# A change to a kernel

A Trainium2 kernel in Tile. Each change is traced through the code before it is run; then its result is given, and at the end why.

## The inputs

From the reference program:

~~~python
kernel_name = 'mk_decoder_preln_d1_seqx_r8_2b5367'
~~~

The reference program's inputs, by name, type and shape:

~~~text
x: float32 [16, 64, 512]
ctx_4096: float32 [16, 64, 512]
mask_1x1xSxS2_ff0: float32 [1, 1, 64, 64]
L0_xattn_Wq: float32 [4096, 512]
L0_xattn_Wk: float32 [1024, 512]
L0_xattn_Wv: float32 [1024, 512]
L0_xattn_Wo: float32 [512, 4096]
L0_xattn_q_norm_w: float32 [128]
L0_xattn_k_norm_w: float32 [128]
L0_ffn_gate_w: float32 [16, 512]
L0_ffn_bias: float32 [16]
L0_ffn_Wg: float32 [16, 256, 512]
L0_ffn_Wu: float32 [16, 256, 512]
L0_ffn_Wd: float32 [16, 512, 256]
L0_ffn_Sg: float32 [256, 512]
L0_ffn_Su: float32 [256, 512]
L0_ffn_Sd: float32 [512, 256]
~~~

## The kernel

This version passes the check below.

~~~python
from contextlib import ExitStack
import concourse.bass as bass
import concourse.tile as tile
from concourse import mybir
from concourse._compat import with_exitstack
from concourse.masks import make_identity, make_upper_triangular
F32 = mybir.dt.float32
I32 = mybir.dt.int32
AF = mybir.ActivationFunctionType
ALU = mybir.AluOpType
AX = mybir.AxisListType
P = 128
N, C, L = 16, 64, 512
NT = N * C // P
DC = L // P
KVH, GRP, HD = 8, 4, 128
E, FI = 16, 256
TOPK = 4
LH = L // 2
LE = 8
GE = 4
EPS = 1e-5
RB = NT
NB = 47
SURE = 32
WB = 4
ROUND = float(3 << 22)
@with_exitstack
def decoder_layer(
    ctx: ExitStack,
    tc: tile.TileContext,
    x: bass.AP,
    ctxt: bass.AP,
    mask: bass.AP,
    wq: bass.AP,
    wk: bass.AP,
    wv: bass.AP,
    wo: bass.AP,
    qw: bass.AP,
    kw: bass.AP,
    gate: bass.AP,
    bias: bass.AP,
    wg: bass.AP,
    wu: bass.AP,
    wd: bass.AP,
    sg: bass.AP,
    su: bass.AP,
    sd: bass.AP,
    halves: bass.AP,
    blocks: bass.AP,
    before: bass.AP,
    out: bass.AP,
):
    nc = tc.nc
    V, S, T, G = nc.vector, nc.scalar, nc.tensor, nc.gpsimd
    const = ctx.enter_context(tc.tile_pool(name="const", bufs=1))
    keep = ctx.enter_context(tc.tile_pool(name="keep", bufs=1))
    small = ctx.enter_context(tc.tile_pool(name="small", bufs=4))
    wqp = ctx.enter_context(tc.tile_pool(name="wqp", bufs=2))
    heads = ExitStack()
    kvp = heads.enter_context(tc.tile_pool(name="kvp", bufs=1))
    psum = ctx.enter_context(tc.tile_pool(name="psum", bufs=3, space=bass.MemoryType.PSUM))
    def bank(tag, bufs):
        return psum.tile([P, 512], F32, tag=tag, name=tag, bufs=bufs)
    def mm_bank():
        return bank("mm", 2)
    def tr_bank():
        return bank("tr", 2)
    def sc_bank():
        return bank("sc", 4)
    xnT = keep.tile([P, DC, NT * P], F32, tag="xnT", name="xnT")
    acc = keep.tile([P, NT, L], F32, tag="acc", name="acc")
    kT = kvp.tile([P, KVH, NT * P], F32, tag="kT", name="kT")
    v = kvp.tile([P, NT, KVH * HD], F32, tag="v", name="v")
    dram = ctx.enter_context(tc.tile_pool(name="dram", bufs=1, space=bass.MemoryType.DRAM))
    rows_d = dram.tile([NT * P + P, L], F32, tag="rows", name="rows_d")
    p1 = ExitStack()
    one = p1.enter_context(tc.tile_pool(name="one", bufs=1))
    two = p1.enter_context(tc.tile_pool(name="two", bufs=2))
    xs = one.tile([P, N, LH], F32, tag="xs", name="xs")
    xf = one.tile([P, N * LH], F32, tag="xn", name="xf")
    xn = xf.rearrange("p (n l) -> p n l", n=N)
    xg = xf.rearrange("p (g n e) -> p g n e", n=N, e=LE)
    wk_sb = one.tile([P, DC, KVH * HD], F32, tag="wk", name="wk_sb")
    wv_sb = one.tile([P, DC, KVH * HD], F32, tag="wv", name="wv_sb")
    ctx_tiles = {}
    def load_ctx(i):
        ct = two.tile([P, DC, P], F32, tag="ctx", name="ct")
        nc.sync.dma_start(ct, ctxt[i])
        ctx_tiles[i] = ct
    load_ctx(0)
    for h in range(2):
        cols = slice(h * 512, (h + 1) * 512)
        nc.sync.dma_start(wk_sb[:, :, cols], wk[:, :, cols])
    for q in range(4):
        for h in range(2):
            S.dma_start(
                xs[h * C : (h + 1) * C, 4 * q : 4 * q + 4, :],
                x[4 * q : 4 * q + 4, :, h * LH : (h + 1) * LH].rearrange("n c l -> c n l"),
            )
    load_ctx(1)
    for h in range(2):
        cols = slice(h * 512, (h + 1) * 512)
        nc.sync.dma_start(wv_sb[:, :, cols], wv[:, :, cols])
    ident = const.tile([P, P], F32, tag="ident", name="ident")
    make_identity(nc, ident)
    halves_sb = const.tile([P, P], F32, tag="halves", name="halves_sb")
    G.dma_start(halves_sb, halves)
    blocks_sb = const.tile([P, P], F32, tag="blocks", name="blocks_sb")
    G.dma_start(blocks_sb, blocks)
    before_sb = const.tile([P, E, E], F32, tag="before", name="before_sb")
    G.dma_start(before_sb, before.partition_broadcast(P))
    mask_sb = const.tile([P, C], F32, tag="mask", name="mask_sb")
    for h in range(2):
        G.dma_start(mask_sb[h * C : (h + 1) * C, :], mask)
    qw_sb = const.tile([P, 1], F32, tag="qw", name="qw_sb")
    G.dma_start(qw_sb, qw)
    kw_sb = const.tile([P, 1], F32, tag="kw", name="kw_sb")
    G.dma_start(kw_sb, kw)
    kqw_sb = const.tile([P, 1], F32, tag="kqw", name="kqw_sb")
    V.tensor_mul(kqw_sb, kw_sb, qw_sb)
    gate_sb = const.tile([P, DC, E], F32, tag="gate", name="gate_sb")
    G.dma_start(gate_sb, gate)
    bias_sb = const.tile([P, E], F32, tag="bias", name="bias_sb")
    G.dma_start(bias_sb, bias.partition_broadcast(P))
    eps_sb = const.tile([P, 1], F32, tag="eps", name="eps_sb")
    V.memset(eps_sb, EPS)
    heps_sb = const.tile([P, 1], F32, tag="heps", name="heps_sb")
    V.memset(heps_sb, HD * EPS)
    wq_tiles = {}
    def load_wq(g):
        w = wqp.tile([P, DC, GRP * HD], F32, tag="wq", name="wq_sb")
        nc.sync.dma_start(w, wq[g])
        wq_tiles[g] = w
    def split_norm(dst_of, src):
        st = small.tile([P, N, 6], F32, tag="st", name="st", bufs=1)
        mv = small.tile([P, N, 2], F32, tag="mv", name="mv", bufs=1)
        for n in range(N):
            V.bn_stats(st[:, n, :], src[:, n, :])
            V.bn_aggr(mv[:, n, :], st[:, n, :])
        mh = small.tile([P, N], F32, tag="mh", name="mh", bufs=1)
        V.tensor_copy(mh, mv[:, :, 0])
        pm = tr_bank()
        T.matmul(pm[:, :N], halves_sb, mh, start=True, stop=True)
        mean = small.tile([P, N], F32, tag="mean", name="mean", bufs=1)
        V.tensor_copy(mean, pm[:, :N])
        dev = small.tile([P, N], F32, tag="dev", name="dev", bufs=1)
        V.tensor_sub(dev, mh, mean)
        V.tensor_mul(dev, dev, dev)
        V.tensor_add(dev, dev, mv[:, :, 1])
        pv = tr_bank()
        T.matmul(pv[:, :N], halves_sb, dev, start=True, stop=True)
        std = small.tile([P, N], F32, tag="std", name="std", bufs=1)
        S.activation(std, pv[:, :N], AF.Sqrt, bias=eps_sb)
        rstd = small.tile([P, N], F32, tag="rstd", name="rstd", bufs=1)
        V.reciprocal(rstd, std)
        for n in range(N):
            dst = dst_of(n)
            row = src[:, n, :]
            if len(dst.shape) == 3:
                row = row.rearrange("p (g e) -> p g e", e=LE)
            V.tensor_scalar(
                dst, row, mean[:, n : n + 1], rstd[:, n : n + 1], ALU.subtract, ALU.mult
            )
    def keys_values(i):
        ct = ctx_tiles.pop(i)
        if i + 2 < NT:
            load_ctx(i + 2)
        kraw = two.tile([P, KVH, HD], F32, tag="kraw", name="kraw")
        ss = small.tile([P, KVH], F32, tag="ss", name="ss")
        for h in range(2):
            kp = mm_bank()
            for d in range(DC):
                T.matmul(
                    kp, ct[:, d, :], wk_sb[:, d, h * 512 : (h + 1) * 512],
                    start=(d == 0), stop=(d == DC - 1),
                )
            kh = kraw[:, 4 * h : 4 * h + 4, :]
            S.activation(kh.rearrange("p h d -> p (h d)"), kp, AF.Square)
            V.tensor_reduce(ss[:, 4 * h : 4 * h + 4], kh, AX.X, ALU.add)
            V.tensor_copy(kh.rearrange("p h d -> p (h d)"), kp)
        for h in range(2):
            vp = mm_bank()
            for d in range(DC):
                T.matmul(
                    vp, ct[:, d, :], wv_sb[:, d, h * 512 : (h + 1) * 512],
                    start=(d == 0), stop=(d == DC - 1),
                )
            S.copy(v[:, i, h * 512 : (h + 1) * 512], vp)
        rk = small.tile([P, KVH], F32, tag="rk", name="rk")
        S.activation(rk, ss, AF.Sqrt, bias=eps_sb, scale=1.0 / HD)
        V.reciprocal(rk, rk)
        V.tensor_mul(kraw, kraw, rk.unsqueeze(2).to_broadcast([P, KVH, HD]))
        for h in range(2):
            tp = tr_bank()
            for j in range(4):
                T.transpose(tp[:, j * P : (j + 1) * P], kraw[:, 4 * h + j, :], ident)
            S.activation(
                kT[:, 4 * h : 4 * h + 4, i * P : (i + 1) * P],
                tp.rearrange("p (j t) -> p j t", j=4), AF.Copy, scale=kqw_sb,
            )
    def batch_attention(q):
        g0 = q * GE * LE
        def group(g, rows=slice(0, P)):
            return xf[rows, (q * GE + g) * P : (q * GE + g + 1) * P]
        qp = tr_bank()
        for g in range(GE):
            T.transpose(qp[:, g * P : (g + 1) * P], group(g), ident)
        qt = two.tile([P, GE, P], F32, tag="qt1", name="qt1")
        S.copy(qt.rearrange("p g c -> p (g c)"), qp)
        probs = []
        for h in range(2):
            hs = slice(h * C, (h + 1) * C)
            sp = sc_bank()
            for g in range(GE):
                T.matmul(
                    sp[:, g * P : (g + 1) * P], group(g, hs), group(g, hs),
                    start=True, stop=True,
                )
            pr = two.tile([P, GE, P], F32, tag="pr", name="pr", bufs=3)
            V.scalar_tensor_tensor(
                pr, sp.rearrange("p (g m) -> p g m", g=GE), C**-0.5,
                blocks_sb.unsqueeze(1).to_broadcast([P, GE, P]), ALU.mult, ALU.add,
            )
            nm = small.tile([P, GE], F32, tag="nm", name="nm")
            V.tensor_reduce(nm, pr, AX.X, ALU.max, negate=True)
            rs = small.tile([P, GE], F32, tag="rs", name="rs")
            for g in range(GE):
                S.activation(
                    pr[:, g, :], pr[:, g, :], AF.Exp, bias=nm[:, g : g + 1],
                    accum_out=rs[:, g : g + 1],
                )
            V.reciprocal(rs, rs)
            V.tensor_mul(pr, pr, rs.unsqueeze(2).to_broadcast([P, GE, P]))
            probs.append(pr)
        mp = sc_bank()
        for h in range(2):
            tp = tr_bank()
            for g in range(GE):
                T.transpose(tp[:, g * P : (g + 1) * P], probs[h][:, g, :], ident)
            pt = two.tile([P, GE, P], F32, tag="pt1", name="pt1")
            S.copy(pt.rearrange("p g n -> p (g n)"), tp)
            for g in range(GE):
                T.matmul(
                    mp[h * C : (h + 1) * C, g * P : (g + 1) * P],
                    qt[:, g, h * C : (h + 1) * C], pt[:, g, :], start=True, stop=True,
                )
        xv = xs[:, :, g0 : g0 + GE * LE].rearrange("p n (g e) -> p g n e", e=LE)
        V.tensor_add(xv, mp.rearrange("p (g n e) -> p g n e", g=GE, e=LE), xv)
    keys_values(0)
    split_norm(lambda n: xg[:, :, n, :], xs)
    for n in range(N):
        xv = xs[:, n, :].rearrange("p (g e) -> p g e", e=LE)
        G.tensor_add(xv, xv, xg[:, :, n, :])
    keys_values(1)
    for i in range(4):
        batch_attention(2 * i)
        keys_values(i + 2)
        batch_attention(2 * i + 1)
    for h2 in range(2):
        for h in range(2):
            G.dma_start(
                acc[h2 * C : (h2 + 1) * C, :, h * LH : (h + 1) * LH],
                xs[h * C : (h + 1) * C, :, :].rearrange("c (i b) l -> c i b l", b=2)[:, :, h2, :],
            )
    split_norm(lambda n: xn[:, n, :], xs)
    load_wq(0)
    load_wq(1)
    keys_values(6)
    keys_values(7)
    for n0 in range(0, N, 4):
        for k in range(2):
            tp = tr_bank()
            for j in range(4):
                T.transpose(tp[:, j * P : (j + 1) * P], xn[:, n0 + j, k * P : (k + 1) * P], ident)
            for h in range(2):
                src = tp.rearrange("p (j h c) -> p j h c", j=4, h=2)[:, :, h, :]
                dst = xnT[:, 2 * h + k, n0 * C : (n0 + 4) * C].rearrange("p (j c) -> p j c", j=4)
                if h == 0:
                    V.tensor_copy(dst, src)
                else:
                    S.copy(dst, src)
    p1.close()
    work = heads.enter_context(tc.tile_pool(name="work", bufs=2))
    shared = ctx.enter_context(tc.tile_pool(name="shared", bufs=1, side="right"))
    route = ctx.enter_context(tc.tile_pool(name="route", bufs=1, side="right"))
    wo_tiles = {}
    def load_wo(g):
        w = work.tile([P, GRP, L], F32, tag="wo", name="wo_sb")
        nc.sync.dma_start(w, wo[g])
        wo_tiles[g] = w
    qk_tiles = {}
    def queries(g, u):
        th = u // 2
        if u % 2 == 0:
            qk = work.tile([P, 8, 5 * C], F32, tag="qk", name="qk", bufs=3)
            G.tensor_copy(
                qk[:, :, 2 * C : 3 * C],
                kT[:, g, th * 512 : (th + 1) * 512].rearrange("p (b k) -> p b k", k=C),
            )
            qk_tiles[g, th] = qk
        qk, w = qk_tiles[g, th], wq_tiles[g]
        for h in (2 * (u % 2), 2 * (u % 2) + 1):
            qp = mm_bank()
            for d in range(DC):
                T.matmul(
                    qp, w[:, d, h * HD : (h + 1) * HD], xnT[:, d, th * 512 : (th + 1) * 512],
                    start=(d == 0), stop=(d == DC - 1),
                )
            c0 = (h + h // 2) * C
            S.copy(qk[:, :, c0 : c0 + C], qp.rearrange("p (b q) -> p b q", q=C))
    def softmaxed(g, u):
        qk = qk_tiles[g, u // 2]
        pr = work.tile([P, 8, C], F32, tag="prob", name="prob")
        by_pair = pr.rearrange("p (j h b) k -> p j b h k", j=2, h=2)
        for j in range(2):
            ss = small.tile([P, 2, 2], F32, tag="qss", name="qss")
            sps = []
            for b in range(2):
                at = qk[:, 4 * (u % 2) + 2 * j + b, :]
                sp = sc_bank()
                T.matmul(sp[:, : 3 * C], at[:, : 2 * C], at[:, : 3 * C], start=True, stop=True)
                T.matmul(sp[:, 3 * C : 6 * C], at[:, 3 * C :], at[:, 2 * C :], start=True, stop=True)
                for hp in range(2):
                    own = sp[:, hp * 4 * C : hp * 4 * C + 2 * C]
                    V.scalar_tensor_tensor(
                        own, own, 1.0, ident, ALU.mult, ALU.mult, accum_out=ss[:, b, hp : hp + 1]
                    )
                sps.append(sp)
            S.activation(ss, ss, AF.Ln, bias=heps_sb)
            S.activation(ss, ss, AF.Exp, scale=-0.5)
            for b in range(2):
                V.tensor_tensor(
                    by_pair[:, j, b], sps[b][:, 2 * C : 4 * C].rearrange("p (h k) -> p h k", h=2),
                    ss[:, b, :].unsqueeze(2).to_broadcast([P, 2, C]), ALU.mult,
                )
        V.tensor_add(pr, pr, mask_sb.unsqueeze(1).to_broadcast([P, 8, C]))
        mx = small.tile([P, 8], F32, tag="mx", name="mx")
        V.tensor_reduce(mx, pr, AX.X, ALU.max)
        V.tensor_sub(pr, pr, mx.unsqueeze(2).to_broadcast([P, 8, C]))
        S.activation(pr, pr, AF.Exp)
        sm = small.tile([P, 8], F32, tag="sm", name="sm")
        V.tensor_reduce(sm, pr, AX.X, ALU.add)
        V.reciprocal(sm, sm)
        V.tensor_mul(pr, pr, sm.unsqueeze(2).to_broadcast([P, 8, C]))
        return pr
    def attended(g, u, pr):
        tp = tr_bank()
        for a in range(4):
            T.transpose(
                tp[:, a * P : (a + 1) * P], pr[:, 2 * a : 2 * a + 2, :], ident
            )
        pt = work.tile([P, 2, 2 * P], F32, tag="pt", name="pt")
        S.copy(pt.rearrange("p j t -> p (j t)"), tp)
        at = work.tile([P, 2 * GRP, P], F32, tag="at", name="at")
        pv = [sc_bank() for _ in range(2)]
        for j in range(2):
            for b in range(2):
                rows = slice(b * C, (b + 1) * C)
                T.matmul(
                    pv[b][:, j * 256 : (j + 1) * 256],
                    v[rows, 2 * u + j, g * HD : (g + 1) * HD], pt[rows, j, :],
                    start=True, stop=True,
                )
        V.tensor_copy(at[:, :, :C], pv[0].rearrange("p (a q) -> p a q", a=2 * GRP))
        S.copy(at[:, :, C:], pv[1].rearrange("p (a q) -> p a q", a=2 * GRP))
        return at
    def projected(g, u, at):
        w = wo_tiles[g]
        for j in range(2):
            i = 2 * u + j
            op = mm_bank()
            for h in range(GRP):
                T.matmul(
                    op, at[:, j * GRP + h, :], w[:, h, :], start=(h == 0), stop=(h == GRP - 1)
                )
            V.tensor_add(acc[:, i, :], op, acc[:, i, :])
    def normed_tile(i):
        st = small.tile([P, 6], F32, tag="st3", name="st3")
        mv = small.tile([P, 2], F32, tag="mv3", name="mv3")
        V.bn_stats(st, acc[:, i, :])
        V.bn_aggr(mv, st)
        rs = small.tile([P, 1], F32, tag="rs3", name="rs3")
        S.activation(rs, mv[:, 1:2], AF.Sqrt, bias=eps_sb)
        V.reciprocal(rs, rs)
        xm = route.tile([P, L], F32, tag="xm", name="xm", bufs=2)
        V.tensor_scalar(xm, acc[:, i, :], mv[:, 0:1], rs, ALU.subtract, ALU.mult)
        tp = tr_bank()
        for d in range(DC):
            T.transpose(tp[:, d * P : (d + 1) * P], xm[:, d * P : (d + 1) * P], ident)
        S.copy(xnT[:, :, i * P : (i + 1) * P], tp.rearrange("p (d t) -> p d t", d=DC))
        nc.sync.dma_start(rows_d[i * P : (i + 1) * P, :], xm)
    zero_sb = route.tile([P, L], F32, tag="xm", name="zero_sb", bufs=2)
    G.memset(zero_sb, 0.0)
    G.dma_start(rows_d[NT * P :, :], zero_sb)
    ones_sb = route.tile([P, P], F32, tag="ones", name="ones_sb")
    G.memset(ones_sb, 1.0)
    tri_sb = route.tile([P, P], F32, tag="tri", name="tri_sb")
    make_upper_triangular(nc, tri_sb, diag=False)
    iota_sb = route.tile([P, P], F32, tag="iota", name="iota_sb")
    G.iota(iota_sb, [[1, P]], channel_multiplier=0, allow_small_or_imprecise_dtypes=True)
    region_sb = route.tile([P, E], F32, tag="region", name="region_sb")
    G.iota(region_sb, [[NT * P, E]], channel_multiplier=0, allow_small_or_imprecise_dtypes=True)
    choice_sb = route.tile([P, TOPK, E], F32, tag="choice", name="choice_sb")
    G.iota(choice_sb, [[1, TOPK], [0, E]], channel_multiplier=0, allow_small_or_imprecise_dtypes=True)
    token_sb = route.tile([P, NT], F32, tag="token", name="token_sb")
    G.iota(token_sb, [[P, NT]], base=-NT * P, channel_multiplier=1, allow_small_or_imprecise_dtypes=True)
    part_i = route.tile([P, 1], I32, tag="parti", name="part_i")
    G.iota(part_i, [[0, 1]], channel_multiplier=1)
    owner_i = route.tile([P, 1], I32, tag="owneri", name="owner_i")
    V.tensor_single_scalar(owner_i, part_i, 3, ALU.logical_shift_right)
    first_i = route.tile([P, 1], I32, tag="firsti", name="first_i")
    V.tensor_single_scalar(first_i, part_i, RB - 1, ALU.bitwise_and)
    owner_sb = route.tile([P, 1], F32, tag="owner", name="owner_sb")
    V.tensor_copy(owner_sb, owner_i)
    first_sb = route.tile([P, 1], F32, tag="first", name="first_sb")
    V.tensor_copy(first_sb, first_i)
    V.tensor_scalar_mul(first_sb, first_sb, float(P))
    pad_sb = route.tile([P, 1], F32, tag="pad", name="pad_sb")
    V.tensor_copy(pad_sb, part_i)
    V.tensor_scalar_add(pad_sb, pad_sb, float(NT * P))
    taken = route.tile([P, NT + 1, E], F32, tag="taken", name="taken")
    V.memset(taken[:, 0, :], 0.0)
    def routed(i):
        lp = tr_bank()
        for d in range(DC):
            T.matmul(
                lp[:, :E], xnT[:, d, i * P : (i + 1) * P], gate_sb[:, d, :],
                start=(d == 0), stop=(d == DC - 1),
            )
        sc = route.tile([P, E], F32, tag="rsc", name="rsc", bufs=2)
        S.activation(sc, lp[:, :E], AF.Sigmoid)
        V.tensor_add(sc, sc, bias_sb)
        other = sc.unsqueeze(1).to_broadcast([P, E, E])
        own = sc.unsqueeze(2).to_broadcast([P, E, E])
        gt = route.tile([P, E, E], F32, tag="gt", name="gt", bufs=1)
        eq = route.tile([P, E, E], F32, tag="eq", name="eq", bufs=1)
        rank = route.tile([P, E], F32, tag="rank", name="rank", bufs=2)
        V.tensor_tensor(gt, other, own, ALU.is_gt)
        V.tensor_tensor(eq, other, own, ALU.is_equal)
        V.tensor_mul(eq, eq, before_sb)
        V.tensor_add(gt, gt, eq)
        V.tensor_reduce(rank, gt, AX.X, ALU.add)
        sel = route.tile([P, E], F32, tag="sel", name="sel", bufs=2)
        V.tensor_single_scalar(sel, rank, TOPK - 0.5, ALU.is_lt)
        cw = route.tile([P, E], F32, tag="cw", name="cw", bufs=2)
        den = route.tile([P, 1], F32, tag="den", name="den", bufs=2)
        V.tensor_mul(cw, sel, sc)
        V.tensor_reduce(den, cw, AX.X, ALU.add)
        V.tensor_scalar_add(den, den, 1e-20)
        V.reciprocal(den, den)
        V.tensor_scalar_mul(cw, cw, den)
        V.tensor_add(taken[:, i + 1, :], taken[:, i, :], sel)
        pp = tr_bank()
        T.matmul(pp[:, :E], ones_sb, taken[:, i, :], start=True, stop=False)
        T.matmul(pp[:, :E], tri_sb, sel, start=False, stop=True)
        slot = route.tile([P, E], F32, tag="slot", name="slot", bufs=2)
        V.tensor_add(slot, pp[:, :E], region_sb)
        oh = route.tile([P, TOPK, E], F32, tag="oh", name="oh", bufs=2)
        V.tensor_tensor(oh, rank.unsqueeze(1).to_broadcast([P, TOPK, E]), choice_sb, ALU.is_equal)
        pick = route.tile([P, 2, TOPK, E], F32, tag="pick", name="pick", bufs=2)
        V.tensor_mul(pick[:, 0], oh, slot.unsqueeze(1).to_broadcast([P, TOPK, E]))
        V.tensor_mul(pick[:, 1], oh, cw.unsqueeze(1).to_broadcast([P, TOPK, E]))
        got = route.tile([P, 2, TOPK], F32, tag="got", name="got", bufs=2)
        V.tensor_reduce(got, pick, AX.X, ALU.add)
        col = route.tile([P, TOPK], F32, tag="col", name="col", bufs=2)
        V.tensor_scalar(col, got[:, 0], 1.0 / P, (P - 1) / (2.0 * P), ALU.mult, ALU.subtract)
        V.tensor_scalar(col, col, ROUND, ROUND, ALU.add, ALU.subtract)
        row = route.tile([P, TOPK], F32, tag="row", name="row", bufs=2)
        V.scalar_tensor_tensor(row, col, -float(P), got[:, 0], ALU.mult, ALU.add)
        val = route.tile([P, TOPK], F32, tag="val", name="val", bufs=2)
        V.tensor_scalar(val, row, -1.0, token_sb[:, i : i + 1], ALU.mult, ALU.add)
        for k in range(TOPK):
            at_col = route.tile([P, P], F32, tag="atcol", name="at_col", bufs=4)
            V.tensor_scalar(at_col, iota_sb, col[:, k : k + 1], None, ALU.is_equal)
            at_row = route.tile([P, 2, P], F32, tag="atrow", name="at_row", bufs=4)
            V.tensor_scalar(
                at_row[:, 0], iota_sb, row[:, k : k + 1], val[:, k : k + 1], ALU.is_equal, ALU.mult
            )
            V.tensor_scalar(
                at_row[:, 1], iota_sb, row[:, k : k + 1], got[:, 1, k : k + 1], ALU.is_equal, ALU.mult
            )
            first, last = i == 0 and k == 0, i == NT - 1 and k == TOPK - 1
            T.matmul(
                table[:, : 2 * P], at_col, at_row.rearrange("p s t -> p (s t)"), start=first, stop=last
            )
    shared_w = {}
    def load_shared():
        sw1 = wqp.tile([P, 2, DC, FI], F32, tag="wq", name="sw1")
        sw2 = wqp.tile([P, FI // P, L], F32, tag="wq", name="sw2")
        nc.sync.dma_start(sw1[:, 0], sg)
        nc.sync.dma_start(sw1[:, 1], su)
        nc.sync.dma_start(sw2, sd)
        shared_w[1], shared_w[2] = sw1, sw2
    def shared_hidden(th):
        z = shared.tile([P, FI // P, 512], F32, tag="sz", name="sz", bufs=1)
        sw1 = shared_w[1]
        for ic in range(FI // P):
            ps = [sc_bank() for _ in range(2)]
            for s in range(2):
                for d in range(DC):
                    T.matmul(
                        ps[s], sw1[:, s, d, ic * P : (ic + 1) * P],
                        xnT[:, d, th * 512 : (th + 1) * 512],
                        start=(d == 0), stop=(d == DC - 1),
                    )
            si = shared.tile([P, 512], F32, tag="ssi", name="ssi", bufs=2)
            S.activation(si, ps[0], AF.Silu)
            V.tensor_mul(z[:, ic, :], ps[1], si)
        return z
    def shared_out(th, z, j, queue):
        sw2 = shared_w[2]
        op = mm_bank()
        for ic in range(FI // P):
            T.matmul(
                op, z[:, ic, j * P : (j + 1) * P], sw2[:, ic, :],
                start=(ic == 0), stop=(ic == FI // P - 1),
            )
        i = th * 4 + j
        V.tensor_add(acc[:, i, :], op, acc[:, i, :])
        queue.dma_start(out[i * P : (i + 1) * P, :], acc[:, i, :])
    def shared_half(th, queue):
        z = shared_hidden(th)
        for j in range(4):
            shared_out(th, z, j, queue)
    load_wo(0)
    for u in range(NT // 2):
        queries(0, u)
    late = None
    for g in range(KVH):
        if g + 2 < KVH:
            load_wq(g + 2)
        if g + 1 < KVH:
            load_wo(g + 1)
        else:
            load_shared()
            table = sc_bank()
        for u in range(NT // 2):
            pr = softmaxed(g, u)
            if late is not None:
                projected(*late)
                if late[0] == KVH - 1:
                    for i in (2 * late[1], 2 * late[1] + 1):
                        normed_tile(i)
                        routed(i)
            if g + 1 < KVH:
                queries(g + 1, u)
            late = (g, u, attended(g, u, pr))
    projected(*late)
    for i in (NT - 2, NT - 1):
        normed_tile(i)
    for i in (NT - 2, NT - 1):
        routed(i)
    totals = route.tile([P, E, RB], F32, tag="totals", name="totals")
    V.tensor_copy(totals, taken[:, NT, :].unsqueeze(2).to_broadcast([P, E, RB]))
    np_ = tr_bank()
    T.matmul(np_[:, 0:1], totals.rearrange("p e r -> p (e r)"), ones_sb[:, 0:1], start=True, stop=True)
    used = route.tile([P, 1], F32, tag="used", name="used")
    V.tensor_tensor(used, np_[:, 0:1], first_sb, ALU.is_gt)
    jp = tr_bank()
    T.matmul(jp[:, 0:1], tri_sb, used, start=True, stop=True)
    place = route.tile([P, 1], F32, tag="place", name="place")
    V.tensor_copy(place, jp[:, 0:1])
    chosen = route.tile([P, NB + 1], F32, tag="chosen", name="chosen")
    V.tensor_scalar(chosen, iota_sb[:, : NB + 1], place, used, ALU.is_equal, ALU.mult)
    table_sb = route.tile([P, 2 * P], F32, tag="table", name="table_sb")
    V.tensor_copy(table_sb, table[:, : 2 * P])
    bp = tr_bank()
    T.matmul(bp[:1, 128 : 128 + NB + 1], owner_sb, chosen, start=True, stop=True)
    T.matmul(bp[:1, 192 : 192 + NB + 1], ones_sb[:, 0:1], chosen, start=True, stop=True)
    T.matmul(bp[:, : NB + 1], table_sb[:, :P], chosen, start=True, stop=True)
    T.matmul(bp[:, 64 : 64 + NB + 1], table_sb[:, P:], chosen, start=True, stop=True)
    expert = route.tile([1, NB + 1], F32, tag="expert", name="expert")
    V.tensor_copy(expert, bp[:1, 128 : 128 + NB + 1])
    fresh = route.tile([1, NB + 1], F32, tag="fresh", name="fresh")
    V.memset(fresh, 1.0)
    runs, turns = (t[:, :SURE].rearrange("o (w r) -> o w r", w=WB) for t in (expert, fresh))
    V.tensor_tensor(turns[:, :, 1:], runs[:, :, 1:], runs[:, :, : SURE // WB - 1], ALU.not_equal)
    V.tensor_tensor(
        fresh[:, SURE : SURE + 1], expert[:, SURE : SURE + 1], expert[:, SURE - 1 : SURE], ALU.not_equal
    )
    V.tensor_tensor(
        fresh[:, SURE + 2 :], expert[:, SURE + 2 :], expert[:, SURE : NB - 1], ALU.not_equal
    )
    V.tensor_mul(fresh, fresh, bp[:1, 192 : 192 + NB + 1])
    in_use = route.tile([1, 1], F32, tag="inuse", name="in_use")
    V.tensor_reduce(in_use, bp[:1, 192 : 192 + NB + 1], AX.X, ALU.add)
    steer = route.tile([1, 2, NB + 1], I32, tag="steer", name="steer")
    count = route.tile([1, 1], I32, tag="count", name="count")
    V.tensor_copy(count, in_use)
    V.tensor_copy(steer[:, 0, :], expert)
    V.tensor_copy(steer[:, 1, :], fresh)
    idx = route.tile([P, NB + 1], I32, tag="idx", name="idx")
    V.tensor_scalar_add(idx, bp[:, : NB + 1], pad_sb)
    weight = route.tile([P, NB + 1], F32, tag="weight", name="weight")
    V.tensor_copy(weight, bp[:, 64 : 64 + NB + 1])
    shared_half(0, nc.sync)
    heads.close()
    moe = ctx.enter_context(tc.tile_pool(name="moe", bufs=2))
    w1_tiles = [moe.tile([P, 2, DC, FI], F32, tag=f"w1{b}", name="w1", bufs=1) for b in range(WB)]
    w2_tiles = [moe.tile([P, FI // P, L], F32, tag=f"w2{b}", name="w2", bufs=1) for b in range(WB)]
    def block(j):
        return SURE // WB * (j % WB) + j // WB if j < SURE else j
    def buffer(j):
        return j % WB if j < SURE else (WB - 1, 0)[j % 2]
    def load_expert(j):
        b = block(j)
        e = nc.sync.value_load(steer[0:1, 0, b : b + 1], min_val=0, max_val=E - 1)
        new = nc.sync.value_load(steer[0:1, 1, b : b + 1], min_val=0, max_val=1)
        for dst, src in (
            (w1_tiles[buffer(j)][:, 0], wg), (w1_tiles[buffer(j)][:, 1], wu), (w2_tiles[buffer(j)], wd),
        ):
            nc.sync.dma_start(
                dst, src[bass.ds(e, 1)].rearrange("o p c f -> p (o c) f"), cond=(new != 0)
            )
    xg_further = [moe.tile([P, L], F32, tag=f"xgf{k}", name="xg", bufs=1) for k in range(4)]
    def gathered(j):
        b = block(j)
        xg = moe.tile([P, L], F32, tag="xg", name="xg", bufs=6) if j < SURE else xg_further[j % 4]
        G.indirect_dma_start(
            xg, None, rows_d, bass.IndirectOffsetOnAxis(idx[:, b : b + 1], axis=0)
        )
        return xg
    def rows_turned(xg):
        tp = tr_bank()
        for d in range(DC):
            T.transpose(tp[:, d * P : (d + 1) * P], xg[:, d * P : (d + 1) * P], ident)
        xt = moe.tile([P, DC, P], F32, tag="xt", name="xt", bufs=3)
        S.copy(xt.rearrange("p d t -> p (d t)"), tp)
        return xt
    def hidden(j, xt):
        hp = sc_bank()
        for d in range(DC):
            T.matmul(
                hp, xt[:, d, :], w1_tiles[buffer(j)][:, :, d, :], start=(d == 0), stop=(d == DC - 1)
            )
        z = moe.tile([P, FI], F32, tag="z", name="z", bufs=3)
        S.activation(z, hp[:, :FI], AF.Silu)
        V.tensor_mul(z, hp[:, FI:], z)
        return z
    def hidden_turned(z):
        tp = tr_bank()
        for c in range(FI // P):
            T.transpose(tp[:, c * P : (c + 1) * P], z[:, c * P : (c + 1) * P], ident)
        zt = moe.tile([P, FI // P, P], F32, tag="zt", name="zt", bufs=3)
        V.tensor_copy(zt.rearrange("p c t -> p (c t)"), tp[:, :FI])
        return zt
    def combined(j, zt):
        b = block(j)
        op = mm_bank()
        for c in range(FI // P):
            T.matmul(
                op, zt[:, c, :], w2_tiles[buffer(j)][:, c, :], start=(c == 0), stop=(c == FI // P - 1)
            )
        y = moe.tile([P, L], F32, tag="y", name="y", bufs=6)
        S.activation(y, op, AF.Copy, scale=weight[:, b : b + 1])
        G.indirect_dma_start(
            out, bass.IndirectOffsetOnAxis(idx[:, b : b + 1], axis=0), y, None,
            bounds_check=NT * P - 1, oob_is_err=False, compute_op=ALU.add,
        )
    AHEAD = 4
    for j in range(WB - 1):
        load_expert(j)
    xgs = {j: gathered(j) for j in range(AHEAD)}
    shared_half(1, G)
    xts = {0: rows_turned(xgs.pop(0))}
    zs = {}
    for j in range(SURE + 1):
        if j + AHEAD < SURE + 2:
            xgs[j + AHEAD] = gathered(j + AHEAD)
        if j + 1 < SURE:
            xts[j + 1] = rows_turned(xgs.pop(j + 1))
        zt = hidden_turned(zs.pop(j - 1)) if j > 0 else None
        if j < SURE:
            zs[j] = hidden(j, xts.pop(j))
        if zt is not None:
            combined(j - 1, zt)
        if j + WB - 1 <= SURE + 1 and j + WB - 1 != SURE:
            load_expert(j + WB - 1)
    load_expert(SURE)
    blocks_used = nc.values_load(
        count[0:1, 0:1],
        engines=[
            mybir.EngineType.PE, mybir.EngineType.DVE, mybir.EngineType.Activation,
            mybir.EngineType.Pool, mybir.EngineType.SP,
        ],
        min_val=SURE, max_val=NB,
    )
    def further(j0):
        pair = [j for j in (j0, j0 + 1) if j < NB]
        after = [j for j in (j0 + 2, j0 + 3) if j < NB]
        with tc.If(blocks_used > j0):
            xts = [rows_turned(xgs.pop(j)) for j in pair]
            for j in after:
                xgs[j] = gathered(j)
            zs = [hidden(j, xt) for j, xt in zip(pair, xts)]
            for j, z in zip(pair, zs):
                combined(j, hidden_turned(z))
            if after:
                for j in after:
                    load_expert(j)
                further(j0 + 2)
    further(SURE)
def kernel(**inputs):
    import numpy as np
    import concourse.bacc as bacc
    from concourse.bass_utils import run_bass_kernel_spmd
    def given(name):
        return np.asarray(inputs[name])
    def chunked(w, parts=None):
        w = w.reshape(parts or 1, -1, w.shape[-1] // P, P).transpose(0, 3, 2, 1)
        return w if parts else w[0]
    wo = given("L0_xattn_Wo").reshape(L, KVH, GRP, HD).transpose(1, 3, 2, 0)
    at = np.arange(P)
    laid = {
        "x": given("x"),
        "ctxt": chunked(given("ctx_4096").reshape(N * C, L), NT),
        "mask": given("mask_1x1xSxS2_ff0").reshape(C, C),
        "wq": chunked(given("L0_xattn_Wq"), KVH),
        "wk": chunked(given("L0_xattn_Wk")),
        "wv": chunked(given("L0_xattn_Wv")),
        "wo": wo,
        "qw": given("L0_xattn_q_norm_w").reshape(HD, 1),
        "kw": given("L0_xattn_k_norm_w").reshape(HD, 1),
        "gate": chunked(given("L0_ffn_gate_w")),
        "bias": given("L0_ffn_bias"),
        "wg": chunked(given("L0_ffn_Wg"), E),
        "wu": chunked(given("L0_ffn_Wu"), E),
        "wd": chunked(given("L0_ffn_Wd"), E),
        "sg": chunked(given("L0_ffn_Sg")),
        "su": chunked(given("L0_ffn_Su")),
        "sd": chunked(given("L0_ffn_Sd")),
        "halves": np.where(at[:, None] % C == at[None, :] % C, 0.5, 0.0).astype(np.float32),
        "blocks": np.where(at[:, None] % LE == at[None, :] % LE, 0.0, -1e30).astype(np.float32),
        "before": (np.arange(E)[None, :] < np.arange(E)[:, None]).astype(np.float32),
    }
    nc = bacc.Bacc("TRN2", target_bir_lowering=False, num_devices=1)
    arrays, args = {}, []
    for name, a in laid.items():
        a = np.ascontiguousarray(a)
        arrays[f"in_{name}_dram"] = a
        args.append(
            nc.dram_tensor(f"in_{name}_dram", a.shape, mybir.dt.from_np(a.dtype), kind="ExternalInput").ap()
        )
    args.append(nc.dram_tensor("out_0_dram", (N * C, L), F32, kind="ExternalOutput").ap())
    with tile.TileContext(nc) as tc:
        decoder_layer(tc, *args)
    r = run_bass_kernel_spmd(nc, [arrays], core_ids=[0])
    return r.results[0]["out_0_dram"].reshape(N, C, L)
~~~

## The check

Each version is built for the chip and then run in the instruction-level simulator with its race detector on. The run must end, and the outputs must be finite and agree with the reference within bounds. A version can fail by a data race, a semaphore race, a deadlock, NaN or inf, wrong values, a read of memory that it has not written, or a refusal by the build. The simulator fills memory that was never written with NaN and refuses most reads of bytes that still belong to an earlier tile. Tile gives a tile its slot at its first write; tiles of one tag take their slots in the order in which the code first writes them, while other ready work may be reordered; a deadlock over slots is found when the kernel is built.

## Change 1, to the kernel above

~~~diff
--- before.py
+++ after.py
@@ -125,8 +125,6 @@
     G.dma_start(bias_sb, bias.partition_broadcast(P))
     eps_sb = const.tile([P, 1], F32, tag="eps", name="eps_sb")
     V.memset(eps_sb, EPS)
-    heps_sb = const.tile([P, 1], F32, tag="heps", name="heps_sb")
-    V.memset(heps_sb, HD * EPS)
     wq_tiles = {}
     def load_wq(g):
         w = wqp.tile([P, DC, GRP * HD], F32, tag="wq", name="wq_sb")
@@ -289,6 +287,17 @@
         w = work.tile([P, GRP, L], F32, tag="wo", name="wo_sb")
         nc.sync.dma_start(w, wo[g])
         wo_tiles[g] = w
+    def inverse_root(x, add, n):
+        x1 = small.tile([P, n], F32, tag=f"ir{n}", name="ir_x")
+        V.tensor_scalar_add(x1, x, add)
+        y = small.tile([P, n], F32, tag=f"iy{n}", name="ir_y")
+        V.tensor_scalar(y.bitcast(I32), x1.bitcast(I32), -0.5, float(0x5F3759DF), ALU.mult, ALU.add)
+        t = small.tile([P, n], F32, tag=f"it{n}", name="ir_t")
+        for _ in range(3):
+            V.tensor_mul(t, y, y)
+            V.scalar_tensor_tensor(t, t, -0.5, x1, ALU.mult, ALU.mult)
+            V.scalar_tensor_tensor(y, t, 1.5, y, ALU.add, ALU.mult)
+        return y
     qk_tiles = {}
     def queries(g, u):
         th = u // 2
@@ -313,27 +322,26 @@
         qk = qk_tiles[g, u // 2]
         pr = work.tile([P, 8, C], F32, tag="prob", name="prob")
         by_pair = pr.rearrange("p (j h b) k -> p j b h k", j=2, h=2)
+        ss = small.tile([P, 2, 2, 2], F32, tag="qss", name="qss")
+        sps = {}
         for j in range(2):
-            ss = small.tile([P, 2, 2], F32, tag="qss", name="qss")
-            sps = []
             for b in range(2):
                 at = qk[:, 4 * (u % 2) + 2 * j + b, :]
-                sp = sc_bank()
+                sp = sps[j, b] = sc_bank()
                 T.matmul(sp[:, : 3 * C], at[:, : 2 * C], at[:, : 3 * C], start=True, stop=True)
                 T.matmul(sp[:, 3 * C : 6 * C], at[:, 3 * C :], at[:, 2 * C :], start=True, stop=True)
                 for hp in range(2):
                     own = sp[:, hp * 4 * C : hp * 4 * C + 2 * C]
                     V.scalar_tensor_tensor(
-                        own, own, 1.0, ident, ALU.mult, ALU.mult, accum_out=ss[:, b, hp : hp + 1]
+                        own, own, 1.0, ident, ALU.mult, ALU.mult, accum_out=ss[:, j, b, hp : hp + 1]
                     )
-                sps.append(sp)
-            S.activation(ss, ss, AF.Ln, bias=heps_sb)
-            S.activation(ss, ss, AF.Exp, scale=-0.5)
-            for b in range(2):
-                V.tensor_tensor(
-                    by_pair[:, j, b], sps[b][:, 2 * C : 4 * C].rearrange("p (h k) -> p h k", h=2),
-                    ss[:, b, :].unsqueeze(2).to_broadcast([P, 2, C]), ALU.mult,
-                )
+        rs = inverse_root(ss.rearrange("p j b h -> p (j b h)"), HD * EPS, 8)
+        rs = rs.rearrange("p (j b h) -> p j b h", j=2, b=2)
+        for (j, b), sp in sps.items():
+            V.tensor_tensor(
+                by_pair[:, j, b], sp[:, 2 * C : 4 * C].rearrange("p (h k) -> p h k", h=2),
+                rs[:, j, b, :].unsqueeze(2).to_broadcast([P, 2, C]), ALU.mult,
+            )
         V.tensor_add(pr, pr, mask_sb.unsqueeze(1).to_broadcast([P, 8, C]))
         mx = small.tile([P, 8], F32, tag="mx", name="mx")
         V.tensor_reduce(mx, pr, AX.X, ALU.max)
~~~

### Trace

1. The diff in order.
   - Hunk 1 removes `heps_sb` and its memset (tag "heps").
   - Hunk 2 adds `inverse_root`: tags `ir8`, `iy8`, `it8` in `small` (4 slots each, [128, 8] F32) and VectorE work only.
   - Hunk 3 widens `ss` to [P, 2, 2, 2] and allocates it once per call. It keeps four `sp` banks (tag "sc") in `sps`, removes the Ln and Exp activations, and moves the scaling after both `j`.

2. Does anything still read `heps_sb`? Its one reader was `S.activation(ss, ss, AF.Ln, bias=heps_sb)`, removed in hunk 3. `HD * EPS` now arrives as an immediate. Closed.

3. Is `inverse_root` legal, and is it right?
   - `x1`, `y` and `t` are SBUF tiles. `x1` is written before its bits are read, `y` before `t = y*y`, and `t` before the next two operations.
   - The bit step is `-0.5 * bits + 0x5F3759DF`. The Trainium skill says VectorE computes in fp32 and converts integer operands. Near 2^30 the rounding is about 128 units, a tiny relative error in a first guess.
   - Each trip gives `y * (1.5 - 0.5*x*y*y)`. Starting 3.4% off, three trips reach fp32 level.
   - The argument is a sum of squares plus 1.28e-3, hence positive. Values close.

4. Does `ss` have every element written? `accum_out=ss[:, j, b, hp : hp + 1]` runs over 2*2*2 = 8 columns, and the flattened view has 8. `rs[:, j, b, :]` uses the same (j b h) order. Closed.

5. Does space hold during the first phase? Bytes per partition, small tiles padded to 32:
   - `one` 65536, `two` 26624, `kvp` 65536, `keep` 32768, `wqp` 16384: 206848.
   - `const` without heps: 3264, giving 210112.
   - `small`: single-buffered tags 832, ten older four-slot tags 1280, three new ones 384: 2496, giving 212608.
   - About 212,800 are usable, so about 200 bytes remain. `ss` at 32 bytes stays inside one padded unit.
   - In the attention phase 92160 leave; `work` 63488, `shared` 8192 and `route` about 20448 come in: about 212576. It fits.

6. PSUM tags: "mm" 2, "tr" 2, "sc" 4, eight banks in all, so "sc" cannot borrow. How long does each `sp` live now?
   - A bank is first written by `T.matmul(sp[:, : 3 * C], ...)` and last read by the `V.tensor_tensor` in `for (j, b), sp in sps.items()`.
   - That read needs `rs`. `rs` comes from `V.tensor_scalar_add(x1, x, add)`, which reads all eight columns of `ss`.
   - Columns 6 and 7 are written by the two `scalar_tensor_tensor` instructions on bank (1,1).
   - So no bank of a call can be released before the fourth has been written and reduced. Each call needs four "sc" slots at once, where the old body needed two.

7. First trip, g=0, u=0: slots hold (0,0), (0,1), (1,0), (1,1). `rs` forms, the four scalings run, and all four are released. `attended` then takes two for `pv` and releases them after its copies. Next call: the two `pv` banks drain without needing any later tile, so four become free. A middle trip, g=3, u=2, is the same. No cycle while nobody else holds a slot.

8. Who else holds "sc" for long? At g=7, `table = sc_bank()`. It has no slot until its first write, `T.matmul(table[:, : 2 * P], ..., start=first, ...)` in `routed(0)`. Its last read is `V.tensor_copy(table_sb, table[:, : 2 * P])`, after the loop and after `routed(7)`.

9. The g=7 trips by hand:
   - u=0: `softmaxed(7,0)` takes four and frees them; `late` is (6,3), so there is no routing; `attended(7,0)` takes two.
   - u=1: `softmaxed(7,1)` takes four, before `table` in code order, and frees them. `late` is (7,0), so `projected`, `normed_tile(0)` and `routed(0)` run. `table` takes one slot. `attended(7,1)` takes two of the other three and frees them.
   - u=2: `softmaxed(7,2)` has three slots for four banks. (0,0), (0,1) and (1,0) fill them. The first matmul of (1,1) needs a fourth.

10. Can any of the four occupied slots be released?
    - The three `sp` banks wait for `rs`, which waits for columns 6 and 7 of `ss`, which need bank (1,1).
    - `table` is released only after `routed(7)`. That needs `normed_tile(7)`, hence `projected(7, 3, ...)`, hence `attended(7,3)`, whose `pv` banks are first written after the banks of `softmaxed(7,2)` in the same tag. Independently, `routed(4)` needs `attended(7,2)`, which needs `pr` from this call.
    - The cycle is therefore (1,1) → slot → `rs` → (1,1), with the alternative through `table` → `routed(4)` → `pr` → `rs` → (1,1). Both ways out are shut.

11. Could reordering avoid it? First writes within a tag keep code order, so `table` always comes before the banks of (7,2). Moving other ready work adds no slot. In the old body each `j` needed two banks and scaled them before the next pair, so the three free slots sufficed; the old Ln and Exp read only that pair's `ss`.

12. Remaining places. The `tensor_tensor` reads one PSUM tensor, `sp`, with `rs` in SBUF, within the one-PSUM-input rule for VectorE. Accesses to each bank are ordered by Tile's tracking. `shared_hidden` takes two "sc" banks only after `table` is read.

13. The finding is the slot cycle at g=7, u=2, certain on every schedule and met when the schedule is built, before any value is computed. The only nearby risk is the integer-view `tensor_scalar` being refused at the build, for which no printed line gives ground. The forecast is a deadlock over the "sc" slots.

Verdict before the run: it deadlocks (chance of passing: 4 in 100).

### Result

The version deadlocked.

~~~text
DeadlockException: Deadlock detected!
Tile sc_4208 (needed by I-4209, InstMatmult from kernel.py::331) is waiting for a slot of tag 'sc' (without tag= or offset=, a tile's tag is its name) of pool 'psum' (bufs=4); all of that tag's slots are held by sc_3866, sc_4193, sc_4198, sc_4203.
If the tiles on a line above must be live at the same time, raise bufs= for their tag or give some of them another tag.
  line 754, in kernel: with tile.TileContext(nc) as tc:
~~~

## Trying a fix

Steps 9 and 10 found it: `sc_4208`, wanted by `I-4209`, is bank (1,1) of `softmaxed(7,2)`; `sc_3866` is `table`, and `sc_4193`, `sc_4198`, `sc_4203` are the three `sp` banks awaiting `rs`. A repair must empty each bank before `rs` exists, keeping the single eight-column root.

~~~diff
--- before.py
+++ after.py
@@ -324,9 +324,8 @@
         by_pair = pr.rearrange("p (j h b) k -> p j b h k", j=2, h=2)
         ss = small.tile([P, 2, 2, 2], F32, tag="qss", name="qss")
-        sps = {}
         for j in range(2):
             for b in range(2):
                 at = qk[:, 4 * (u % 2) + 2 * j + b, :]
-                sp = sps[j, b] = sc_bank()
+                sp = sc_bank()
                 T.matmul(sp[:, : 3 * C], at[:, : 2 * C], at[:, : 3 * C], start=True, stop=True)
                 T.matmul(sp[:, 3 * C : 6 * C], at[:, 3 * C :], at[:, 2 * C :], start=True, stop=True)
@@ -334,13 +333,11 @@
                     own = sp[:, hp * 4 * C : hp * 4 * C + 2 * C]
                     V.scalar_tensor_tensor(
-                        own, own, 1.0, ident, ALU.mult, ALU.mult, accum_out=ss[:, j, b, hp : hp + 1]
+                        own, own, 1.0, ident, ALU.mult, ALU.mult, accum_out=ss[:, j, hp, b : b + 1]
                     )
-        rs = inverse_root(ss.rearrange("p j b h -> p (j b h)"), HD * EPS, 8)
-        rs = rs.rearrange("p (j b h) -> p j b h", j=2, b=2)
-        for (j, b), sp in sps.items():
-            V.tensor_tensor(
-                by_pair[:, j, b], sp[:, 2 * C : 4 * C].rearrange("p (h k) -> p h k", h=2),
-                rs[:, j, b, :].unsqueeze(2).to_broadcast([P, 2, C]), ALU.mult,
-            )
+                V.tensor_copy(
+                    by_pair[:, j, b], sp[:, 2 * C : 4 * C].rearrange("p (h k) -> p h k", h=2)
+                )
+        rs = inverse_root(ss.rearrange("p j h b -> p (j h b)"), HD * EPS, 8)
+        V.tensor_mul(pr, pr, rs.unsqueeze(2).to_broadcast([P, 8, C]))
         V.tensor_add(pr, pr, mask_sb.unsqueeze(1).to_broadcast([P, 8, C]))
         mx = small.tile([P, 8], F32, tag="mx", name="mx")
~~~

Each `sp` bank is now last read by its own copy, which needs only the already allocated `pr`, so three free slots suffice beside `table`. `ss` in (j h b) order matches the eight rows of `pr`, so one multiply scales them correctly. No tile is added; the space total stays 212608 of about 212,800. What remains open is the integer-view `tensor_scalar` and the accuracy of the root, which the deadlock kept from being run. Chance of passing: 87 in 100.

The patched version passed the check.

The pass confirms that releasing banks early cures the fault, with one eight-column root kept; the patched version was not run on a chip. It gives up scaling straight out of PSUM. "must empty each bank before `rs` exists" is too strong: three slots are free beside `table`, so one early release would do. "already allocated `pr`" is false: its slot is given at its first write, now the copy for (0,0).

## Why change 1 failed

The deciding rule comes from the check's text: a slot is given at a tile's first write, in code order within a tag. `table` therefore holds one of the four `sc` slots before the banks of `softmaxed(7, 2)` are first written. Before the change each `j` scaled its two banks before the next pair, so three free slots sufficed beside the same long-lived `table`.

On a chip. The build stops while the instructions are being ordered, so no program exists and nothing reaches a chip.

The trace in hindsight. The forecast of the trace was right; steps 6 and 8 to 11 decided it. One statement is false. Step 12 says "`shared_hidden` takes two "sc" banks only after `table` is read". That is only the code order: the tag's rule puts its first writes after the first write of `table`, with three other slots left, and nothing printed makes them wait for the read by `table_sb`. The finding does not rest on it. The recounted sums of step 5, 212608 and 212576 bytes, hold. The patched version passed with `inverse_root` over eight columns, which settles step 13's doubt about the integer-view `tensor_scalar` at the build, and its values agreed within the bounds.

To carry over. When a change merges per-pair work so that one result needs all of a loop's PSUM banks, count the banks that must be live together and compare that count with the slots of the tag, less any slot that a longer-lived tile of the same tag, such as an accumulator first written later, holds during some trips.
